# A change to a kernel

A Trainium2 kernel in raw Bass. Each change is traced through the code before it is run; then its result is given, and at the end why.

## The inputs

From the reference program:

~~~python
kernel_name = 'mk_decoder_preln_d1_seqx_r8_217c9c'
~~~

The reference program's inputs, by name, type and shape:

~~~text
x: float32 [64, 128, 128]
ctx_1024: float32 [64, 77, 128]
mask_BxSxS2_if1: int32 [64, 128, 77]
L0_attn_Wq: float32 [128, 128]
L0_attn_Wk: float32 [128, 128]
L0_attn_Wv: float32 [128, 128]
L0_attn_Wff: float32 [128, 128]
L0_attn_bff: float32 [128]
L0_xattn_Wq: float32 [128, 128]
L0_xattn_bq: float32 [128]
L0_xattn_Wk: float32 [128, 128]
L0_xattn_bk: float32 [128]
L0_xattn_Wv: float32 [128, 128]
L0_xattn_bv: float32 [128]
L0_xattn_Wo: float32 [128, 128]
L0_xattn_bo: float32 [128]
L0_ffn_Wp: float32 [128, 128]
L0_ffn_sim_matrix: float32 [8, 128]
L0_ffn_temperature: float32 []
L0_ffn_W1: float32 [8, 128, 512]
L0_ffn_b1: float32 [8, 512]
L0_ffn_W2: float32 [8, 512, 128]
L0_ffn_b2: float32 [8, 128]
~~~

## The kernel

This version passes the check below. Parts that the changes do not touch are left out, as marked.

~~~python
import concourse.bass as bass
from concourse import mybir
from contextlib import ExitStack
from math import exp, prod
F32 = mybir.dt.float32
F32R = mybir.dt.float32r
BF16 = mybir.dt.bfloat16
I32 = mybir.dt.int32
U32 = mybir.dt.uint32
ALU = mybir.AluOpType
ACT = mybir.ActivationFunctionType
AX = mybir.AxisListType
B, S, D = 64, 128, 128
# ... lines 14 to 16 left out
NS = 4
NB = B // NS
T = NS * S
# ... lines 20 to 24 left out
HG = H // NG
GP = 64
KM = GP + KS + 3
# ... lines 28 to 59 left out
STAGES = (7, EARLY_BLOCKS, 13, 15, NB)
WITHIN = (22, 29, 33, 37, NT)
NSTAGE = len(STAGES) - 1
LATE_N = NT - EARLY
PIECES = ((0, 2), (2, 4), (4, 6), (6, 7), (7, 9), (9, 11), (11, 13), (13, 15), (15, 16))
TAIL = 7
ADD_FROM = 24
NX = 4
DEEP_FROM = 8
AHEAD_FROM = EARLY + 1
OUT_AFTER = {29: 0, 31: 1, 33: 2, 35: 3, 37: 4, 38: 5}
# ... lines 71 to 78 stand in the diff
        self.sem, self.per, self.base = sem, per, base
    def val(self, block, k=None):
        return block * self.per + (self.base + (self.per if k is None else k))
def program(nc, x, ctx_in, mask, Wq, Wk, Wv, Wff, bff, xWq, xbq, xWk, xbk, xWv, xbv, xWo, xbo,
            Wp, WpT, sim, temp, W12, out):
    ctx = ExitStack()
    with ctx:
        place_of = {}
        def sb(name, shape, dt=F32):
            tile = ctx.enter_context(nc.sbuf_tensor(name, shape, dt))
            place_of[name] = nc.sbuf_base - prod(shape[1:]) * (2 if dt == BF16 else 4)
# ... lines 90 to 92 left out
        def sem(name, per=1):
# ... lines 94 to 96 left out
        x_v = x.rearrange("(n s) p d -> n p s d", s=NS)
# ... lines 98 to 102 left out
        stk = {n: [dram(f"stk_{n}{i}", [3, D, cols], BF16) for i in range(2)]
               for n, cols in (("q", T), ("k", T), ("cq", T), ("ck", TC))}
# ... lines 105 to 109 left out
        w_q, w_k, w_v, w_ff = (sb(n, [128, 128]) for n in ("w_q", "w_k", "w_v", "w_ff"))
# ... lines 111 to 124 left out
        qkbig = sb("qkbig", [128, 4 * HG * T], BF16)
        cbig = sb("cbig", [128, 2 * H * (TC + T)], BF16)
# ... lines 127 to 130 left out
        xin, xagain = sa("xin", [128, NS, D]), sa("xagain", [128, NS, D])
        cin = sa("cin", [SC, NS, D])
        mk = sa("mk", [SC, NS, S], I32)
        mbT = sa("mbT", [SC, T], BF16)
        xres, x2, x3 = (sa(n, [128, NS, D]) for n in ("xres", "x2", "x3"))
        x2res = pair("x2res", [128, NS, D])
        xn = {n: sa(f"xn_{n}", [128, NS, D]) for n in ("1", "2")}
        xnT = {n: sa(f"xnT_{n}", [128, T]) for n in ("1", "2", "3")}
# ... lines 139 to 144 left out
        parts = {n: sa(f"parts_{n}", [128, 3, T], BF16) for n in ("q", "k", "cq")}
        parts["ck"] = sa("parts_ck", [128, 3, TC], BF16)
        parts["m"] = parts["cm"] = sa("parts_m", [3 * H, T], BF16)
        place = {n: (2, 1, 0) if n in ("k", "ck") else (0, 1, 2) for n in parts}
        rest = {n: sa(f"rest_{n}", [128, T]) for n in ("q", "k")}
        rest["cq"] = rest["q"]
        rest["ck"] = sa("rest_ck", [128, TC])
        def stacks(tile, at, rows, heads, cols):
            return [tile[0:rows, at + i * heads * cols:at + (i + 1) * heads * cols].rearrange("p (h t) -> p h t", h=heads)
                    for i in range(2)]
        qs, ks = stacks(qkbig, 0, KM, HG, T), stacks(qkbig, 2 * HG * T, KM, HG, T)
        cks, cqs = stacks(cbig, 0, CR, H, TC), stacks(cbig, 2 * H * TC, CR, H, T)
# ... lines 157 to 159 left out
        probs = [sa(f"probs{i}", [128, T]) for i in range(4)]
        oT = dict.fromkeys("sc", sa("oT", [128, NO, T]))
        rden = {n: sa(f"rden_{n}", [128, NS, H]) for n in ("s", "c")}
        on = dict.fromkeys("sc", sa("on", [128, NS, H, DH]))
        onT = dict.fromkeys("sc", sa("onT", [128, T]))
# ... lines 165 to 187 left out
        xh, xl = ([over(f"{n}{i}", old) for i, old in enumerate(olds)] for n, olds in (("xh", ("xnT_1", "xin")), ("xl", ("xn_1", "rest_k"))))
# ... lines 189 to 200 left out
        def piece_of(m):
            lo, hi = PIECES[m]
            return slice(4 * lo, 4 * hi), slice(lo * T, hi * T), 4 * (hi - lo)
        const_in = sem("const_in")
# ... lines 205 to 209 left out
        x_in, c_in, mk_in = sem("x_in", 16), sem("c_in", 16), sem("mk_in", 16)
# ... lines 211 to 215 left out
        ln_ok = {n: sem(f"ln{n}_ok", NS) for n in "123"}
        ONE = ("x1T", "x2T", "x3T", "cT", "q", "k", "v", "cq", "ck", "cv", "m", "cm", "onT_s", "onT_c",
               "y_s", "y_c", "pj0", "pj1", "rank")
        filled = {n: sem(f"{n}_filled") for n in ONE}
        drained = {n: sem(f"{n}_drained") for n in ONE}
# ... lines 221 to 224 left out
        part2 = {n: sem(f"{n}_part2") for n in part1}
        part3 = {n: sem(f"{n}_part3") for n in part1}
        split = {n: sem(f"{n}_split", 4) for n in ("m", "cm")}
        dumped = {n: sem(f"{n}_dumped", 16) for n in ("q", "k", "cq", "ck")}
# ... lines 229 to 258 left out
        y12_in = [follow(s, 32) for s in (x_in, xa_in)]
# ... lines 260 to 262 left out
        CONSTS = [(w_q, Wq), (w_k, Wk), (w_v, Wv), (w_ff, Wff), (cw_q, xWq), (cw_k, xWk), (cw_v, xWv), (cw_o, xWo),
# ... lines 264 to 268 left out
        widths = dict(cnt=E, need=E, full=E, seg=32, segs0=32, segs1=32, starts=17, skips=16, over=16, levels=E * 5 + 1,
                      snap=E * NSTAGE, tls=E, ends=E, pre=E, rest_rows=E, base_i=E, cum=E * E,
                      more=E * (B * S // TS), past=EARLY * 16, red=LATE_N, iota2=LATE_N, row_base=LATE_N, tab_f=2 * NT)
        at = {n: sum(list(widths.values())[:k]) for k, n in enumerate(widths)}
        scrap = sb("scrap", [128, sum(widths.values())])
        (cnt, need, full, seg, segs0, segs1, starts, skips, over_n, levels, snap, tls, ends, pre, rest_rows, base_i, cum, more, past,
         red, iota2, row_base, tab_f) = (scrap[:, at[n]:at[n] + w] for n, w in widths.items())
# ... lines 276 to 281 left out
        seg_l, segs0_l, segs1_l = (over(f"{n}_l", "probs3", 0, F32, (128, 512))[:, 64 * k:64 * k + 64]
                                   for k, n in enumerate(("seg", "segs0", "segs1")))
        need_l, starts_l, skips_l = (over(f"{n}_l", "probs3", 0, F32, (128, 512))[:, 192 + 48 * k:240 + 48 * k]
                                     for k, n in enumerate(("need", "starts", "skips")))
        bv_x = scrap[:, 0:128]
        below = sb("below", [128, E, E])
        def out_bank(b, k):
            return 1 - k if b == NB - 1 else k
        def gate_bank(b):
            return 1 if b == NB - 1 else 0
        def gate_of(t):
# ... lines 293 to 300 stand in the diff
            return max((j for j in range(i) if buffer_of(j) == buffer_of(i)), default=None)
        def hi32(ap):
            return ap.bitcast(F32)
        def stage_of(m):
            return STAGES.index(min(b for b in STAGES if b >= PIECES[m][1]))
        def results_of(m, k):
            c, rows, n = piece_of(m)
            return y12_d[k * B * S + rows.start:k * B * S + rows.stop].rearrange("(p c) d -> p c d", c=n)
        def written(engine, m):
            upto = WITHIN[stage_of(m)]
            for k in range(NY):
# ... lines 312 to 315 left out
        def on_(b):
            return not isinstance(b, int) or 0 <= b < NB
        def steps(engine, body, after={}):
# ... lines 319 to 322 left out
        def wait_block(engine, s, b, k=None):
            if on_(b):
                engine.wait_ge(s.sem, s.val(b, k))
# ... lines 326 to 328 left out
        with nc.Block() as block:
            @block.sync
            def _(sp):
                def constants():
                    for dst, src in CONSTS[::2]:
                        sp.dma_start(dst[:], src).then_inc(const_in.sem, 16)
                    sp.wait_ge(ident_ok.sem, 7)
                    for b in range(2):
                        for g in range(NG):
                            ones_under(ks[b], GP * g + KS, slice(0, HG))
                        if b == 0:
                            sp.wait_ge(ln_ok["1"].sem, ln_ok["1"].val(0))
                            sp.dma_start(xin[:], x_v[1]).then_inc(x_in.sem, 16)
# ... lines 342 to 344 left out
                def dump(n, b):
                    sp.wait_ge(part3[n].sem, part3[n].val(b))
                    sp.dma_start(stk[n][b % 2].rearrange("c r t -> r c t"), parts[n][:]).then_inc(dumped[n].sem, 16)
# ... lines 348 to 351 left out
                def stack(n, b, dst):
                    sp.wait_ge(dumped[n].sem, dumped[n].val(b))
# ... lines 354 to 359 left out
                def stack_cross(n, b, dst):
                    sp.wait_ge(dumped[n].sem, dumped[n].val(b))
                    for place, skip in RUNS:
                        left = 3 - skip
                        some = slice(0, left) if n == "cq" else slice(skip, 3)
                        row, view = SC + DH * place, stk[n][b % 2][some].rearrange("c (i g j) t -> g (c i) j t", i=DH, g=NG)
                        for g in range(NG):
                            sp.dma_start(dst[row:row + DH * left, g * HG:(g + 1) * HG, :], view[g]).then_inc(stacked[n].sem, 16)
                def fold(b, dst):
                    sp.wait_ge(drained["m"].sem, drained["m"].val(b))
                    for c in range(3):
# ... lines 371 to 377 stand in the diff
                            if (n, t) != ("ck", 1):
                                stack_cross(n, t - 1, dst[1 - par])
                    if on_(t):
                        wait_block(sp, mb_ok, t - 1)
                        sp.dma_start(mk[:], mask_v[t]).then_inc(mk_in.sem, 16)
                    if on_(t - 3):
                        sp.wait_ge(drained["y_c"].sem, drained["y_c"].val(t - 3))
                        sp.dma_start(x3_v[t - 3], x3[:]).then_inc(x3_st.sem, 16)
                    if on_(t + 2):
                        dump("q", t + 2)
                        dump("k", t + 2)
                    if on_(t):
# ... lines 390 to 398 stand in the diff
                        for n, dst in (("q", qs), ("k", ks)):
                            wait_block(sp, st_f["s"], t)
                            stack(n, t + 2, dst[par])
                    if on_(t + 1):
                        if t + 1 >= FOLDS_ACT:
                            fold(t + 1, qs[1 - par])
                        wait_block(sp, filled["cT"], t)
# ... lines 406 to 411 stand in the diff
                    if t == 0:
                        stack_cross("ck", 0, cks[0])
                    if on_(t):
                        dump("cq", t)
                    if t in BURSTS:
                        for i in range(BURSTS[t][1], BURSTS[t][1] + 2):
                            load(i)
                def load(i):
                    if i == 0:
                        sp.wait_ge(tab_ok.sem, 1)
# ... lines 422 to 499 left out
            def _(pool):
# ... lines 501 to 521 left out
                def power(n, b):
                    pool.wait_ge(ln_st[n].sem, ln_st[n].val(b))
                    wait_block(pool, ln_ok[n], b - 1)
                    nc.gpsimd.tensor_scalar(lnve[n][:], lnmv[n][:, :, 1], LN_EPS, None, ALU.add).then_inc(ln_rs[n].sem, 1)
                    nc.gpsimd.tensor_scalar(lnnm[n][:], lnmv[n][:, :, 0], -1.0, None, ALU.mult).then_inc(ln_rs[n].sem, 1)
                    pool.wait_ge(ln_rs[n].sem, ln_rs[n].val(b, 2))
                    nc.gpsimd.tensor_tensor(out=lnrs[n][:], in0=lnve[n][:], in1=mhalf[:], op=ALU.pow)\
                        .then_inc(ln_rs[n].sem, 1)
                    pool.wait_ge(ln_rs[n].sem, ln_rs[n].val(b))
                    nc.gpsimd.tensor_tensor(out=lnnm[n][:], in0=lnnm[n][:], in1=lnrs[n][:], op=ALU.mult)\
                        .then_inc(ln_nm[n].sem, 1)
# ... lines 533 to 550 left out
                def third(n, b):
                    pool.wait_ge(part2[n].sem, part2[n].val(b))
                    nc.gpsimd.tensor_tensor(out=parts[n][:, place[n][2], :], in0=rest[n][:], in1=parts[n][:, 1, :],
                                            op=ALU.subtract).then_inc(part3[n].sem, 1)
                def twin(b, row):
                    pool.wait_ge(ln_ok["3"].sem, ln_ok["3"].val(b))
                    nc.gpsimd.tensor_copy(row[:, :, 1, 0:D], row[:, :, 0, 0:D]).then_inc(twin_ok.sem, 1)
                    nc.gpsimd.iota(row[:, :, :, D].bitcast(I32), pattern=[[S, NS], [B * S, 2]], base=b * T, channel_multiplier=1)\
# ... lines 559 to 599 left out
                def body(t, par):
# ... lines 601 to 610 left out
                    if on_(t - 1):
                        if t == 1:
                            pool.wait_ge(gate_set.sem, 7)
                        wait_block(pool, drained["y_c"], t - 3)
                        pool.wait_ge(drained["y_s"].sem, drained["y_s"].val(t - 1))
                        residual(x2res[1 - par], x2, bo_b, x2res_ok)
                    if t < NB and on_(t - 4):
                        enlist(t - 4, 1, "s", 6)
                    if on_(t - 3):
                        power("3", t - 3)
                    if t < NB and on_(t - 4):
# ... lines 622 to 642 stand in the diff
                        lo, hi = BURSTS[t]
                        for i in range(lo, hi):
                            rows(t - 4, 4 * (i - lo), 4 * (i - lo) + 4, i)
                        result_rows(t)
                    elif on_(t - 3):
# ... lines 648 to 654 stand in the diff
                    if on_(t):
                        wait_block(pool, mask_ok, t - 1)
                        pool.wait_ge(mk_in.sem, mk_in.val(t))
                        pool.nop(nofuse=True)
                        nc.gpsimd.tensor_scalar(out=mbT[:].rearrange("k (s p) -> k s p", s=NS), in0=mk[:], scalar1=0.0,
# ... lines 660 to 665 stand in the diff
                        .then_inc(preset["ck"].sem, 1)
                def first_places():
                    pool.wait_ge(ident_ok.sem, 9)
                    places(0)
                def numbers():
                    pool.wait_ge(const_in.sem, 16 * len(CONSTS))
                    pool.wait_ge(gate_set.sem, 4)
                    nc.gpsimd.tensor_tensor(out=sim_rn[:], in0=sim_ss[:], in1=mhalf[0:E, 0:1], op=ALU.pow)\
                        .then_inc(iotas.sem, 1)
                    nc.gpsimd.iota(iota_r[:], pattern=[[REGION, E]], base=0, channel_multiplier=0,
                                   allow_small_or_imprecise_dtypes=True).then_inc(iotas.sem, 1)
# ... lines 677 to 707 left out
                for i in range(LATE, NT):
# ... lines 709 to 711 left out
                    if i == 5:
                        rows(NB - 2, 4, 6, i)
                        power("3", NB - 1)
# ... lines 715 to 739 left out
            def _(act):
                for dst, src in CONSTS[1::2]:
                    act.dma_start(dst[:], src).then_inc(const_in.sem, 16)
                def evac(dst, n, b, bank, cols=T, rows=128):
                    act.wait_ge(filled[n].sem, filled[n].val(b))
                    nc.scalar.activation(dst, wb[bank][0:rows, 0:cols], ACT.Copy).then_inc(drained[n].sem, 1)
                def first(n, b, bias=None):
                    p = parts[n]
                    act.wait_ge(filled[n].sem, filled[n].val(b))
                    src = wb[BANK[n]][0:p.shape[0], 0:p.shape[2]]
                    if bias is None:
                        i = nc.scalar.activation(p[:, place[n][0], :], src, ACT.Copy)
                    else:
                        i = nc.scalar.activation(p[:, place[n][0], :], src, ACT.Identity, bias=bias[:, 0:1])
                    i.then_inc(part1[n].sem, 1)
                def fold(b, dst):
                    act.wait_ge(drained["cm"].sem, drained["cm"].val(b))
                    for c in range(3):
                        act.dma_start(dst[CS + c:CS + c + 1, :, :], parts["cm"][H * c:H * (c + 1), :]).then_inc(stacked["cm"].sem, 16)
                def first_folds(b, dst):
                    act.wait_ge(drained["m"].sem, drained["m"].val(b))
                    for c in range(3):
                        for g in range(NG):
                            row, head = GP * g + KS + c, H * c + HG * g
                            act.dma_start(dst[row:row + 1, :, :], parts["m"][head:head + HG, :]).then_inc(stacked["m"].sem, 16)
                def second(n, b):
                    act.wait_ge(drained[n].sem, drained[n].val(b))
                    nc.scalar.activation(parts[n][:, 1, :], rest[n][:], ACT.Copy).then_inc(part2[n].sem, 1)
                def normalise(n, b, src, s):
                    if s == 0:
                        act.wait_ge(ln_nm[n].sem, ln_nm[n].val(b))
                    to = xrow[b % 2][:, s, 0, 0:D] if n == "3" else xn[n][:, s, :]
                    nc.scalar.activation(to, src[:, s, :], ACT.Identity, bias=lnnm[n][:, s:s + 1],
                                         scale=lnrs[n][:, s:s + 1]).then_inc(ln_ok[n].sem, 1)
# ... lines 774 to 780 left out
                            nc.scalar.activation(probs[e % 4][0:rows], sc_a[e % 2][0:rows], ACT.Exp, scale=scale)\
                                .then_inc(exp_ok[n].sem, 1)
                            if e == 11:
                                out_T(n, b, 0)
                        between(u)
                    if on_(b):
                        out_T(n, b, 1)
                def out_T(n, b, k):
                    act.wait_ge(pv_ok[n].sem, pv_ok[n].val(b, 8 * k + 8))
                    nc.scalar.activation(oT[n][:, k, :], pv[k][:], ACT.Copy).then_inc(oT_ok[n].sem, 1)
                def body(t, par):
# ... lines 792 to 800 stand in the diff
                            evac(parts["cm"][:], "cm", t - 2, 0, rows=3 * H)
                        if u == (5 if t < NB else 7) and on_(t - 1):
                            if t == 1:
                                act.wait_ge(preset["cv"].sem, 4)
                            act.wait_ge(filled["cv"].sem, filled["cv"].val(t - 1))
                            nc.scalar.activation(in_pair(cvaug[1 - par])[0:SC, :, :, 0:DH],
                                                 wb[0][0:SC, :].rearrange("p (q g i) -> p q g i", g=NG, i=DH),
                                                 ACT.Copy).then_inc(drained["cv"].sem, 1)
                        if u == 7 and t < NB and on_(t - 2):
# ... lines 810 to 834 stand in the diff
                        if 0 <= u < 0 + NS and on_(t - 3) and t <= NB:
                            norm3(t - 3, u)
                        if u == 4 and on_(t):
                            evac(onT["s"][:], "onT_s", t, 1)
                        if u == gate_of(t)["turned"] and on_(t - 3):
# ... lines 840 to 858 stand in the diff
                            context_queries(t, u - 15)
                        if t in OPENED and u == OPENED[t][1] + 1:
                            high(OPENED[t][0])
                            if t == NB + 1:
                                split_w(LATE)
                    attend("s", t, 128, float(D) ** -0.5, in_x)
                    if t in BURSTS:
                        burst(*BURSTS[t])
                    attend("c", t - 2, SC, float(DH) ** -0.5, in_y)
                    if on_(t) and t > 0:
                        second("cq", t)
# ... lines 870 to 875 stand in the diff
                    if k == 2:
                        first("cq", b, bq_c)
                    if b == 0 and k == 4:
                        second("cq", b)
                def turned(b):
                    evac(xnT["3"][:], "x3T", b, gate_bank(b))
                def squares(b, half):
                    n = f"pj{half}"
                    act.wait_ge(filled[n].sem, filled[n].val(b))
                    for k in range(2):
                        s, a = 2 * half + k, (D + E) * k
# ... lines 887 to 895 left out
                def norm3(b, s):
# ... lines 897 to 900 left out
                    normalise("3", b, x3, s)
# ... lines 902 to 948 left out
                def last_block(i, c):
                    b = NB - 1
                    if (i, c) == (4, 0):
                        evac(onT["c"][:], "onT_c", b, 1)
# ... lines 953 to 971 left out
            def _(dve):
# ... lines 973 to 983 left out
                def stats(n, b, src):
                    wait_block(dve, ln_nm[n], b - 1)
                    for s in range(NS):
                        i = nc.vector.bn_stats(lnst[n][:, s, :], src[:, s, :])
                    i.then_inc(ln_st[n].sem, 1)
                    dve.wait_ge(ln_st[n].sem, ln_st[n].val(b, 1))
                    dve.nop(nofuse=True)
                    for s in range(NS):
                        i = nc.vector.bn_aggr(lnmv[n][:, s, :], lnst[n][:, s, :])
                    i.then_inc(ln_st[n].sem, 1)
                def remainder(n, b, bias=None):
                    p, r = parts[n], rest[n]
                    dve.wait_ge(part1[n].sem, part1[n].val(b))
                    src = wb[BANK[n]][0:p.shape[0], 0:p.shape[2]]
                    if bias is None:
                        i = nc.vector.tensor_tensor(out=r[:], in0=src, in1=p[:, place[n][0], :], op=ALU.subtract)
                    else:
                        i = nc.vector.scalar_tensor_tensor(out=r[:], in0=src, scalar=bias[:, 0:1], in1=p[:, place[n][0], :],
                                                           op0=ALU.add, op1=ALU.subtract)
                    i.then_inc(drained[n].sem, 1)
# ... lines 1004 to 1060 left out
                def weigh(b):
# ... lines 1062 to 1064 left out
                    dve.wait_ge(ln_ok["3"].sem, ln_ok["3"].val(b))
# ... lines 1066 to 1089 left out
                def masks(b, dst, k):
# ... lines 1091 to 1095 left out
                    nc.vector.tensor_copy(dst[0:SC, k * n:(k + 1) * n, :], mbT[:].unsqueeze(1).broadcast_to([SC, n, T]))\
                        .then_inc(mask_ok.sem, 1)
                def body(t, par):
                    def in_x(u):
                        if u < NO and on_(t - 3):
                            divide("c", t - 3, u)
                        if u in MASKS and on_(t - 1):
                            masks(t - 1, cqs[1 - par], MASKS.index(u))
                        if u == 6 and on_(t - 3):
                            wait_block(dve, x3_st, t - 4)
                            add_residual("c", t - 3, x2res[1 - par], x3)
# ... lines 1107 to 1121 stand in the diff
                        if u < NO and on_(t):
                            divide("s", t, u)
                        if u == 6 and on_(t):
                            wait_block(dve, x2res_ok, t - 1)
# ... lines 1126 to 1132 stand in the diff
                            choose(t - 3)
                        if u == gate_of(t)["mark"] and on_(t - 3):
                            mark(t - 3)
                        if u == gate_of(t)["weigh"] and on_(t - 3):
                            weigh(t - 3)
                        if u == gate_of(t)["route"] and on_(t - 3):
                            route(t - 3)
                        if u == 18 and on_(t) and t > 0:
                            wait_block(dve, part3["q"], t + 2)
                            remainder("cq", t, bq_c)
                        if t - 3 == EARLY_BLOCKS - 1 and u == 17:
# ... lines 1144 to 1152 left out
                            split_both(LATE)
                        if t == NB + 1 and u == 17:
                            divide("c", NB - 1, 0)
                        if u == 3 and t in BURSTS:
                            result(BURSTS[t][1] - 1)
                    def in_x_too(u):
                        in_x(u)
                        if t - 3 == EARLY_BLOCKS and 0 < u < 10:
                            early_table(u)
                        if u == 2 and t in BURSTS:
                            split_both(BURSTS[t][0])
# ... lines 1164 to 1169 stand in the diff
                    maxima("cm", t - 1, SC, in_y)
                def low(i):
                    dve.wait_ge(xh_ok.sem, xh_ok.val(i))
                    nc.vector.tensor_tensor(out=xl[i % 2], in0=x_bank[:], in1=hi32(xh[i % 2]), op=ALU.subtract)\
                        .then_inc(xl_ok.sem, 1)
                def split_w(i):
                    dve.wait_ge(w_in[i % NW].sem, w_in[i % NW].val(i // NW))
                    if i >= NY:
                        dve.wait_ge(yT_ok.sem, yT_ok.val(i - NY))
                    nc.vector.tensor_copy(bias[i % NY][:], wraw[i % NW][:, F + FC * D:F + FC * D + FC + 1]).then_inc(bias_ok.sem, 1)
                    dve.wait_ge(wh_ok.sem, wh_ok.val(i))
# ... lines 1181 to 1190 left out
                def split_both(i):
                    if i == 0:
                        dve.wait_ge(dumped["cq"].sem, dumped["cq"].val(NB - 1))
# ... lines 1194 to 1266 left out
                def steps_between(out, first):
                    n = out.shape[1]
                    step(nc.vector.tensor_tensor(out=out, in0=first[:, 1:n + 1], in1=first[:, 0:n], op=ALU.subtract))
# ... lines 1270 to 1409 left out
                def gate():
                    dve.wait_ge(const_in.sem, 16 * len(CONSTS))
# ... lines 1412 to 1439 left out
                def last_block(i, c):
# ... lines 1441 to 1446 left out
                    if (i, c) == (4, 3):
                        stats("3", b, x3)
# ... lines 1449 to 1471 left out
            def _(pe):
# ... lines 1473 to 1479 left out
                def transposes(n, b, bank, pieces, rows):
                    claim(bank, n, b)
                    for j, src in enumerate(pieces):
                        w = src.shape[0]
                        i = nc.tensor.transpose(wb[bank][0:rows, j * w:(j + 1) * w], src, ident[0:w, 0:w])
                    i.then_inc(filled[n].sem, 1)
                def product(n, b, lhsT, rhs, cols):
                    claim(BANK[n], n, b)
                    nc.tensor.matmul(wb[BANK[n]][:, 0:cols], lhsT, rhs, start=True, stop=True).then_inc(filled[n].sem, 1)
# ... lines 1489 to 1527 left out
                    i.then_inc(pv_ok[n].sem, 1)
                def beside(attn, maxi, between):
                    for u in range(STEPS):
                        if maxi and u < UNITS:
                            scores(maxi[0], maxi[1], u, *maxi[2:])
                        if attn:
                            n, b, qst, kst, va, cols, last = attn
                            if LEAD <= u < UNITS + LEAD:
                                shifted(n, b, u - LEAD, qst, kst, cols)
                            if u >= LEAD + 2 and u % 2 == 0:
                                values(n, b, u - LEAD - 3, va, last)
# ... lines 1539 to 1544 stand in the diff
                        transposes("x2T", b, 1, [xn["2"][:, s, :] for s in range(NS)], 128)
                    if k == 2:
                        pe.wait_ge(drained["x2T"].sem, drained["x2T"].val(b))
                        product("cq", b, cw_q[:], xnT["2"][:], T)
                def maxima_T(n, b):
                    claim(BANK[n], n, b)
                    pe.wait_ge(split[n].sem, split[n].val(b))
                    for s in range(NS):
                        i = nc.tensor.matmul(wb[BANK[n]][0:3 * H, s * S:(s + 1) * S],
                                             third_m[:, s].rearrange("p c h -> p (c h)"), identb[:], start=True, stop=True)
                    i.then_inc(filled[n].sem, 1)
# ... lines 1556 to 1570 left out
                def body(t, par):
                    def in_x(u):
                        if u < NO and on_(t - 3):
                            outputs_T("c", t - 3, u)
                        if u == 3 and on_(t - 3):
                            divided_T("c", t - 3)
                        if u == 4 and t >= NB and on_(t - 2):
                            maxima_T("cm", t - 2)
                        if u == (4 if t < NB else 6) and on_(t - 1):
                            by_token("cv", t - 1, 0, cT, cw_v[:], D, SC)
                        if u == 5 and on_(t - 3):
                            project("c", t - 3, cw_o)
                        if u == 6 and t < NB and on_(t - 2):
# ... lines 1584 to 1605 stand in the diff
                        if u == 3 and on_(t):
                            divided_T("s", t)
                        if u == gate_of(t)["turn"] and on_(t - 3):
                            turn3(t - 3)
                        if u == 5 and on_(t):
                            project("s", t, w_ff)
                        if u == 6 and on_(t + 1) and t >= FOLDS_ACT - 1:
# ... lines 1613 to 1620 stand in the diff
                            count_before(t - 3)
                        if t in OPENED and u == OPENED[t][1]:
                            front(OPENED[t][0])
                        if t == NB + 1 and u == 16:
                            outputs_T("c", NB - 1, 0)
                        if u == 2 and t in BURSTS:
                            back(BURSTS[t][1] - 1)
                    if t == -1:
                        for u in range(STEPS):
                            in_x(u)
                    attn = maxi = None
                    wait_block(pe, max_ok["cm"], t - 2)
                    if on_(t):
                        pe.wait_ge(drained["v"].sem, drained["v"].val(t))
                        pe.wait_ge(stacked["m"].sem, stacked["m"].val(t))
                        attn = ("s", t, qs[par], ks[par], vaug[par], S, ("c", t - 3))
                    if on_(t + 1):
# ... lines 1638 to 1641 left out
                        maxi = ("m", t + 1, qs[1 - par], ks[1 - par], S)
# ... lines 1643 to 1651 left out
                    if on_(t + 1) and t < FOLDS_ACT - 1:
# ... lines 1653 to 1676 left out
                def turn3(b):
                    pe.wait_ge(ln_ok["3"].sem, ln_ok["3"].val(b))
                    transposes("x3T", b, gate_bank(b), [xrow[b % 2][:, s, 0, 0:D] for s in range(NS)], 128)
                def gate_scores(b, half):
# ... lines 1681 to 1683 left out
                    for k in range(2):
                        s = 2 * half + k
                        i = nc.tensor.matmul(wb[half][:, (D + E) * k:(D + E) * (k + 1)], xnT["3"][:, s * S:(s + 1) * S],
# ... lines 1687 to 1732 left out
                def rest(i, c):
# ... lines 1734 to 1737 left out
                def tile(i, before, behind, between=None):
# ... lines 1739 to 1743 left out
                    if before is not None:
                        down(before, 2)
                        rest(before, 2)
# ... lines 1747 to 1749 left out
                    if before is not None:
                        down(before, 3)
                        rest(before, 3)
# ... lines 1753 to 1761 left out
                    rest(i, 0)
# ... lines 1763 to 1765 left out
                    rest(i, 1)
                def last_half(i):
                    for c in (2, 3):
                        down(i, c)
                        rest(i, c)
# ... lines 1771 to 1797 left out
def kernel(x, ctx_1024, mask_BxSxS2_if1, L0_attn_Wq, L0_attn_Wk, L0_attn_Wv, L0_attn_Wff, L0_attn_bff, L0_xattn_Wq,
# ... lines 1799 to 1810 left out
    arrays = {
        "x": a(x), "ctx": a(ctx_1024), "mask": a(mask_BxSxS2_if1).transpose(0, 2, 1),
        "Wq": a(L0_attn_Wq).T[:, by_place], "Wk": a(L0_attn_Wk).T[:, by_place], "Wv": a(L0_attn_Wv).T[:, by_slot],
        "Wff": a(L0_attn_Wff).T[by_slot], "bff": a(L0_attn_bff),
        "xWq": a(L0_xattn_Wq).T[:, by_place], "xbq": a(L0_xattn_bq)[by_place],
        "xWk": a(L0_xattn_Wk).T[:, by_place], "xbk": a(L0_xattn_bk)[by_place],
        "xWv": a(L0_xattn_Wv).T[:, by_slot], "xbv": a(L0_xattn_bv)[by_slot], "xWo": a(L0_xattn_Wo).T[by_slot], "xbo": a(L0_xattn_bo),
        "Wp": a(L0_ffn_Wp), "WpT": a(L0_ffn_Wp).T, "sim": a(L0_ffn_sim_matrix),
# ... lines 1819 to 1831 left out
~~~

## The check

Each version is built for the chip and then run in the instruction-level simulator with its race detector on. The run must end, and the outputs must be finite and agree with the reference within bounds. A version can fail by a data race, a semaphore race, a deadlock, NaN or inf, wrong values, a read of memory that it has not written, or a refusal by the build. The simulator fills memory that was never written with NaN and refuses most reads of bytes that still belong to an earlier tile.

## Change 1, to the kernel above

~~~diff
--- before.py
+++ after.py
@@ -71,8 +71,9 @@
 GATE = dict(turn=4, turned=5, scores=(8, 9), squares=(8, 9), choose=12, mark=13, odds=14, count=15, weigh=15, route=16)
 LAST_GATE = dict(turn=0, turned=1, scores=(2, 5), squares=(3, 6), choose=9, mark=10, odds=11, count=11, weigh=12, route=12)
 SELF = dict(turn=8, q=10, k=13)
-FIRST_SELF = dict(turn=5, q=7, k=10)
+CROSS_SELF = dict(turn=4, q=6, k=9)
 FOLDS_ACT = 3
+NONE = -9
 OPENED = {NB - 1: (0, 17), NB: (2, 17), NB + 1: (4, 13)}
 class Steps:
     def __init__(self, sem, per, base=0):
@@ -293,8 +294,14 @@
             return LAST_GATE if t == NB + 1 else GATE
         def buffer_of(i):
             return i % 2 if i < DEEP_FROM else i % NX
-        def self_of(t):
-            return FIRST_SELF if t == 0 else SELF
+        def v_step(t):
+            return 2 if t in (-1, 0) else 12
+        def self_block(t, cross):
+            if cross:
+                return t + 3 if t in (-1, 0) else NONE
+            return NONE if t in (0, 1) else t + 2
+        def self_steps(cross):
+            return CROSS_SELF if cross else SELF
         def of_tiles(i):
             return buffer_of(i), sum(buffer_of(j) == buffer_of(i) for j in range(i))
         def before_in_buffer(i):
@@ -371,7 +378,12 @@
                         for g in range(NG):
                             row, head = GP * g + KS + c, H * c + HG * g
                             sp.dma_start(dst[row:row + 1, :, :], parts["m"][head:head + HG, :]).then_inc(stacked["m"].sem, 16)
+                def next_input(b):
+                    wait_block(sp, ln_ok["1"], b - 1)
+                    sp.dma_start(xin[:], x_v[b]).then_inc(x_in.sem, 16)
                 def body(t, par):
+                    if t == -1:
+                        next_input(2)
                     if on_(t - 1):
                         for n, dst in (("ck", cks), ("cq", cqs)):
                             wait_block(sp, st_f["c"], t - 3)
@@ -390,9 +402,8 @@
                         wait_block(sp, stacked["ck"], t - 1)
                         sp.nop(nofuse=True)
                         dump("ck", t)
-                    if on_(t + 3) and t + 3 != 1:
-                        wait_block(sp, ln_ok["1"], t + 2)
-                        sp.dma_start(xin[:], x_v[t + 3]).then_inc(x_in.sem, 16)
+                    if on_(t + 3) and t + 3 not in (1, 2, 3):
+                        next_input(t + 3)
                     if on_(t + 2):
                         if t + 2 == 1:
                             sp.wait_ge(max_f["m"].sem, max_f["m"].val(0, 1))
@@ -406,6 +417,9 @@
                         sp.dma_start(cin[:], ctx_v[t + 1]).then_inc(c_in.sem, 16)
                         wait_block(sp, xres_ok, t)
                         sp.dma_start(xagain[:], x_v[t + 1]).then_inc(xa_in.sem, 16)
+                        if t == -1:
+                            fold(0, qs[0])
+                            next_input(3)
                     if t == NB - 1:
                         load(0)
                         load(1)
@@ -622,21 +636,27 @@
                         enlist(t - 4, 2, "s", 11)
                     if t == 1:
                         third("cq", 0)
-                    if on_(t + 2):
+                    if on_(self_block(t, False)):
                         third("q", t + 2)
                     if on_(t):
                         third("ck", t)
-                    if on_(t + 2):
-                        pool.wait_ge(drained["k"].sem, drained["k"].val(t + 2))
-                        nc.gpsimd.tensor_copy(parts["k"][:, 1, :], rest["k"][:]).then_inc(part2["k"].sem, 1)
-                        third("k", t + 2)
+                    if on_(self_block(t, False)):
+                        keys(t + 2)
+                    if t in (-1, 0):
+                        power("1", t + 3)
                     if on_(t + 1):
                         shares("m", t + 1)
+                    if on_(self_block(t, True)):
+                        third("q", t + 3)
+                    if t == -1:
+                        keys(2)
                     if t < NB and on_(t - 4):
                         enlist(t - 4, 3, "c", 2)
                         enlist(t - 4, 4, "c", 5)
                     if on_(t):
                         power("2", t)
+                    if t == 0:
+                        keys(3)
                     if t < NB and on_(t - 4):
                         enlist(t - 4, 5, "c", 9)
                     if t in BURSTS:
@@ -648,7 +668,7 @@
                         norms(t - 3)
                     if t < NB and on_(t - 4):
                         enlist(t - 4, 6, "c", 12)
-                    if on_(t + 3):
+                    if on_(t + 3) and t not in (-1, 0):
                         power("1", t + 3)
                     if t < NB and on_(t - 4):
                         enlist(t - 4, 7, "c", 15)
@@ -660,6 +680,10 @@
                                                 scalar2=MASKED, op0=ALU.is_equal, op1=ALU.mult).then_inc(mb_ok.sem, 1)
                         if t > 0:
                             third("cq", t)
+                def keys(b):
+                    pool.wait_ge(drained["k"].sem, drained["k"].val(b))
+                    nc.gpsimd.tensor_copy(parts["k"][:, 1, :], rest["k"][:]).then_inc(part2["k"].sem, 1)
+                    third("k", b)
                 def places(i):
                     nc.gpsimd.tensor_copy(cks[i][0:SC].rearrange("p h (s k) -> p (h s) k", k=SC),
                                           identb[0:SC, 0:SC].unsqueeze(1).broadcast_to([SC, H * NS, SC]))\
@@ -792,9 +816,10 @@
                     def in_x(u):
                         if t == 1:
                             context_queries(0, u - 1)
-                        at = 0 if t == 0 else 2
-                        if at <= u < at + NS and on_(t + 2):
-                            normalise("1", t + 2, xin, u - at)
+                        if 2 <= u < 2 + NS and on_(self_block(t, False)):
+                            normalise("1", t + 2, xin, u - 2)
+                        if t == 0 and 10 <= u < 10 + NS:
+                            normalise("1", 3, xin, u - 10)
                         if u == 4 and on_(t - 3):
                             evac(onT["c"][:], "onT_c", t - 3, 1)
                         if u == 5 and t >= NB and on_(t - 2):
@@ -810,25 +835,14 @@
                             evac(parts["cm"][:], "cm", t - 2, 0, rows=3 * H)
                         if u == (8 if t < NB else 6) and on_(t - 2):
                             fold(t - 2, cqs[par])
-                        if u == self_of(t)["turn"] and on_(t + 2):
-                            evac(xnT["1"][:], "x1T", t + 2, 0)
                         if u == 9 and on_(t):
                             evac(cT[:], "cT", t, 1, TC)
                         if u == 10 and t == -2:
                             act.wait_ge(const_in.sem, 16 * len(CONSTS))
-                        if u == self_of(t)["q"] and on_(t + 2):
-                            if t + 2 >= 1:
-                                act.wait_ge(dumped["q"].sem, dumped["q"].val(t + 1))
-                            first("q", t + 2)
+                        projections(self_block(t, False), False, u)
                         if u == 11 and on_(t):
                             wait_block(act, dumped["ck"], t - 1)
                             first("ck", t, bk_c)
-                        if u == self_of(t)["q"] + 2 and on_(t + 2):
-                            second("q", t + 2)
-                        if u == self_of(t)["k"] and on_(t + 2):
-                            if t + 2 >= 1:
-                                act.wait_ge(dumped["k"].sem, dumped["k"].val(t + 1))
-                            first("k", t + 2)
                         if u == 13 and on_(t):
                             second("ck", t)
                     def in_y(u):
@@ -840,19 +854,23 @@
                             turned(t - 3)
                         if u == (7 if t >= FOLDS_ACT - 1 else 0) and on_(t + 1):
                             evac(parts["m"][:], "m", t + 1, 0, rows=3 * H)
-                        if u == 0 and on_(t + 1) and t + 1 < FOLDS_ACT:
+                        if u == 0 and 0 < t + 1 < FOLDS_ACT:
                             first_folds(t + 1, qs[1 - par])
+                        if t == -1 and u == 1:
+                            for s in range(NS):
+                                normalise("1", 2, xin, s)
                         if u in gate_of(t)["squares"] and on_(t - 3):
                             squares(t - 3, gate_of(t)["squares"].index(u))
                         if 10 <= u < 10 + NS and on_(t):
                             normalise("2", t, x2, u - 10)
-                        if u == 13 and on_(t + 2):
+                        if u == v_step(t) + 1 and on_(t + 2):
                             if t + 2 == 0:
                                 act.wait_ge(preset["v"].sem, 4)
                             act.wait_ge(filled["v"].sem, filled["v"].val(t + 2))
                             nc.scalar.activation(in_pair(vaug[par])[:, :, :, 0:DH],
                                                  wb[0][:].rearrange("p (q g i) -> p q g i", g=NG, i=DH),
                                                  ACT.Copy).then_inc(drained["v"].sem, 1)
+                        projections(self_block(t, True), True, u)
                         if u == gate_of(t)["odds"] and on_(t - 3):
                             odds(t - 3)
                         if on_(t) and t > 0:
@@ -870,6 +888,20 @@
                     if t in BURSTS or t + 1 in BURSTS:
                         if t <= NB:
                             split_w(OPENED[t][0])
+                def projections(b, cross, u):
+                    at = self_steps(cross)
+                    if u == at["turn"] and on_(b):
+                        evac(xnT["1"][:], "x1T", b, 0)
+                    if u == at["q"] and on_(b):
+                        if b >= 1:
+                            act.wait_ge(dumped["q"].sem, dumped["q"].val(b - 1))
+                        first("q", b)
+                    if u == at["q"] + 2 and on_(b):
+                        second("q", b)
+                    if u == at["k"] and on_(b):
+                        if b >= 1:
+                            act.wait_ge(dumped["k"].sem, dumped["k"].val(b - 1))
+                        first("k", b)
                 def context_queries(b, k):
                     if k == 0:
                         evac(xnT["2"][:], "x2T", b, 1)
@@ -1107,15 +1139,18 @@
                         if u == 7 and on_(t - 3):
                             stats("3", t - 3, x3)
                         if t == 1 and u == 4:
-                            wait_block(dve, part3["q"], 2)
+                            wait_block(dve, part3["q"], 3)
                             remainder("cq", 0, bq_c)
-                        if u == self_of(t)["q"] + 1 and on_(t + 2):
+                        if t == 0 and u == 3:
+                            dve.wait_ge(x_in.sem, x_in.val(3))
+                            stats("1", 3, xin)
+                        if u == SELF["q"] + 1 and on_(self_block(t, False)):
                             wait_block(dve, part3["cq"], t - 1)
                             remainder("q", t + 2)
                         if u == 12 and on_(t):
                             wait_block(dve, part3["ck"], t - 1)
                             remainder("ck", t, bk_c)
-                        if u == self_of(t)["k"] + 1 and on_(t + 2):
+                        if u == SELF["k"] + 1 and on_(self_block(t, False)):
                             wait_block(dve, part3["k"], t + 1)
                             remainder("k", t + 2)
                     def in_y(u):
@@ -1126,7 +1161,12 @@
                             add_residual("s", t, xres, x2)
                         if u == 7 and on_(t):
                             stats("2", t, x2)
-                        if u == 10 and on_(t + 3):
+                        if u == CROSS_SELF["q"] + 1 and on_(self_block(t, True)):
+                            remainder("q", t + 3)
+                        if u == CROSS_SELF["k"] + 1 and on_(self_block(t, True)):
+                            wait_block(dve, part3["k"], t + 2)
+                            remainder("k", t + 3)
+                        if u == 10 and on_(t + 3) and t not in (-1, 0):
                             dve.wait_ge(x_in.sem, x_in.val(t + 3))
                             stats("1", t + 3, xin)
                         if u == gate_of(t)["choose"] and on_(t - 3):
@@ -1164,6 +1204,8 @@
                     if t == -1:
                         for u in range(STEPS):
                             in_x(u)
+                        dve.wait_ge(x_in.sem, x_in.val(2))
+                        stats("1", 2, xin)
                     maxima("m", t + 1, S, in_x_too if t != -1 else None)
                     if t in BURSTS:
                         burst(*BURSTS[t])
@@ -1539,6 +1581,18 @@
                                 values(n, b, u - LEAD - 2, va, last)
                         if between is not None:
                             between(u)
+                def projections(b, cross, u):
+                    at = self_steps(cross)
+                    if u == at["turn"] and on_(b):
+                        pe.wait_ge(ln_ok["1"].sem, ln_ok["1"].val(b))
+                        transposes("x1T", b, 0, [xn["1"][:, s, :] for s in range(NS)], 128)
+                    if u == at["q"] and on_(b):
+                        pe.wait_ge(drained["x1T"].sem, drained["x1T"].val(b))
+                        if b == 0:
+                            pe.wait_ge(const_in.sem, 16 * len(CONSTS))
+                        product("q", b, w_q[:], xnT["1"][:], T)
+                    if u == at["k"] and on_(b):
+                        product("k", b, w_k[:], xnT["1"][:], T)
                 def context_queries(b, k):
                     if k == 0:
                         pe.wait_ge(ln_ok["2"].sem, ln_ok["2"].val(b))
@@ -1584,22 +1638,13 @@
                             maxima_T("cm", t - 2)
                         if t == 1:
                             context_queries(0, u)
-                        if u == self_of(t)["turn"] and on_(t + 2):
-                            pe.wait_ge(ln_ok["1"].sem, ln_ok["1"].val(t + 2))
-                            transposes("x1T", t + 2, 0, [xn["1"][:, s, :] for s in range(NS)], 128)
                         if u == 9 and on_(t):
                             pe.wait_ge(c_in.sem, c_in.val(t))
                             transposes("cT", t, 1, [cin[:, s, :] for s in range(NS)], 128)
-                        if u == self_of(t)["q"] and on_(t + 2):
-                            pe.wait_ge(drained["x1T"].sem, drained["x1T"].val(t + 2))
-                            if t == -2:
-                                pe.wait_ge(const_in.sem, 16 * len(CONSTS))
-                            product("q", t + 2, w_q[:], xnT["1"][:], T)
                         if u == 11 and on_(t):
                             pe.wait_ge(drained["cT"].sem, drained["cT"].val(t))
                             product("ck", t, cw_k[:], cT[:], TC)
-                        if u == self_of(t)["k"] and on_(t + 2):
-                            product("k", t + 2, w_k[:], xnT["1"][:], T)
+                        projections(self_block(t, False), False, u)
                     def in_y(u):
                         if u < NO and on_(t):
                             outputs_T("s", t, u)
@@ -1613,8 +1658,9 @@
                             maxima_T("m", t + 1)
                         if u in gate_of(t)["scores"] and on_(t - 3):
                             gate_scores(t - 3, gate_of(t)["scores"].index(u))
-                        if u == 12 and on_(t + 2):
+                        if u == v_step(t) and on_(t + 2):
                             by_token("v", t + 2, 0, xnT["1"], w_v[:], D, S)
+                        projections(self_block(t, True), True, u)
                         if on_(t) and t > 0:
                             context_queries(t, u - 14)
                         if u == gate_of(t)["count"] and on_(t - 3):
~~~

### Trace

1. The diff, in order.
   - Constants: FIRST_SELF goes. CROSS_SELF (turn 4, q 6, k 9) and NONE = -9 come.
   - Helpers `v_step`, `self_block` and `self_steps` replace `self_of`.
   - SP: `next_input(2)` opens body(-1). `fold(0, qs[0])` and `next_input(3)` close it. The general xin load skips blocks 1, 2, 3 (xin, x_in, stacked["m"]).
   - Pool: `keys(b)` is factored out. `power("1", t+3)` moves up for t = -1 and 0. `third("q", t+3)`, `keys(2)` and `keys(3)` are placed later.
   - ACT: normalise of block 2 at in_y(1) of t = -1, and of block 3 at in_x(10..13) of t = 0. The projections move to a helper, the v evacuation moves to `v_step + 1`, and the block 0 fold is removed.
   - DVE: stats of blocks 2 and 3 move, the remainders for q and k split into two places, and the part3["q"] wait becomes 3.
   - PE: `projections` helper; v at `v_step`.

2. Block coverage. `self_block(t, False)` gives 0, 1, NONE, NONE, 4 for t = -2..2. `self_block(t, True)` gives 2 at t = -1 and 3 at t = 0. `on_(-9)` is false, so each block is projected once, in rising order.

3. Does v read the right xnT["1"]? At t = -1, `by_token("v", 1, ...)` runs at in_y(2), before x1T of block 2 at in_y(4). At t = 0, v of block 2 runs at in_y(2), before block 3 is turned. At t = 1, v of block 3 runs at in_y(12), before block 4 is turned at t = 2. PE issues these in program order, and ACT's evac waits on `filled["x1T"]`. The values are right.

4. xin. `next_input(2)` waits ln_ok["1"] for block 1, whose normalise is in_x(2..5) of t = -1, with stats and power at t = -2. `next_input(3)` waits for block 2. `next_input(4)` at t = 1 waits for block 3. No load overwrites an unread xin, since the normalise itself follows stats through ln_nm.

5. fold(0) on SP waits `drained["m"].val(0)`, which ACT raises at in_y(0) of t = -1. stacked["m"] then has increments from SP for block 0 and from ACT for block 1. ACT's block 1 DMAs wait drained m 1, which depends on PE's `maxima_T("m", 1)`. PE waits `stacked["m"].val(0)` before the t = 0 attention, and the block 1 maxima come after that wait. The two sets of increments stay apart.

6. At t = -1, can block 2 reach its normalise? Pool issues `third("q", 1)`, `keys(1)`, then `power("1", 2)`. The first two depend on in_x steps of ACT and DVE at t = -1. `third("ck", t)` is skipped, because on_(-1) is false. DVE's `stats("1", 2, xin)` follows its in_x steps. ACT reaches `normalise("1", 2, xin, s)` at in_y(1), after all of in_x, so no circle forms in this trip.

7. rest["q"]. The new `remainder("q", 2)` has no part3 wait of its own. It waits `part1["q"]` for block 2. ACT's first("q", 2) waits `dumped["q"].val(1)`, and SP's dump waits `part3["q"].val(1)`, so the old reader is finished. Block 3 closes the same way through dumped q 2. The cq 0 remainder waits part3 q 3, the latest user.

8. The same trip at t = 0 is different, because on_(0) is true. Pool's printed order after the change is:
   - `if on_(t): third("ck", t)`
   - keys, skipped because self_block(0, False) is NONE
   - `if t in (-1, 0): power("1", t + 3)`, which is power("1", 3)
   - `shares("m", 1)`, and so on.

   What does third("ck", 0) need? It opens with `pool.wait_ge(part2[n].sem, part2[n].val(b))`, so part2["ck"] must be 1. For ck that increment is in ACT's `second`: `nc.scalar.activation(parts[n][:, 1, :], rest[n][:], ACT.Copy).then_inc(part2[n].sem, 1)`. The printed call for block 0 is in ACT's in_x: `if u == 13 and on_(t): second("ck", t)`, with `first("ck", t, bk_c)` at u == 11.

9. What does ACT need before in_x(11) and in_x(13) at t = 0? The new line is `if t == 0 and 10 <= u < 10 + NS: normalise("1", 3, xin, u - 10)`. At u = 10 the slice is s = 0, so normalise executes `act.wait_ge(ln_nm[n].sem, ln_nm[n].val(b))` for n = "1", b = 3. With one increment per block that is value 4. Blocks 0, 1 and 2 supply 3. The fourth is the last instruction of Pool's power("1", 3).

10. Could the fourth increment come from elsewhere? The later Pool call is now `if on_(t + 3) and t not in (-1, 0)`, so at t = 0 it is off. At t = -1 power handles block 2. The only power("1", 3) printed is the one behind third("ck", 0). The left-out Pool lines stand before or after these and cannot reorder them.

11. The circle, then:
    - ACT at in_x(10) waits ln_nm["1"] >= 4.
    - Pool would raise it in power("1", 3), but Pool waits part2["ck"] >= 1 first.
    - ACT would raise part2["ck"] at in_x(13), three steps after its own wait. Even part1["ck"], at in_x(11), lies behind it.

    Each engine's stream issues its waits in program order, and the PSUM page of the Trainium skill describes the ScalarE and GpSimdE queues as strict FIFO, so neither can pass its wait. Before the change, block 2's power ran at the end of t = -1, and its normalise at in_x(0..3) of t = 0 met no ck dependence.

12. Does something else fail earlier? DVE's in_x(3) of t = 0 has x_in for block 3 from `next_input(3)`, so stats do run. xn["1"] for block 2 is rewritten only after ACT has evacuated x1T of block 1. DRAM stk_q0 is rewritten by the block 2 dump only after PE waited for stacked q 0 ahead of the maxima of block 0. The bank claims are in left-out lines, but the printed users keep an order of v, x1T, q, k. No operand breaks an engine rule and no space grows.

13. Forecast: t = -2 and t = -1 complete. At t = 0, ACT and Pool then block on each other through ln_nm["1"] and part2["ck"]. This holds on every schedule, since it rests only on program order in two streams. DVE, PE and SP drain behind them and stop. Nothing found elsewhere comes first, so a deadlock is expected.

Verdict before the run: it deadlocks (chance of passing: 3 in 100).

### Result

The version deadlocked.

~~~text
DeadlockException: Deadlock detected!
simulate(): machine quiescent with 50 timeline(s) still parked — deadlock:
  core 0 I-13051: parked on SemWait { wait: SyncWait { sync_type: semaphore, id: 201, ant_name: Some("exp_s_ok"), wait_mode: sem_ge_imm, wait_value: Some(11), wait_reg: None }, receive_overhead_ns: 29 }
  core 0 I-172: parked on SemWait { wait: SyncWait { sync_type: semaphore, id: 182, ant_name: Some("ck_part3"), wait_mode: sem_ge_imm, wait_value: Some(1), wait_reg: None 
~~~

## Trying a fix

Step 11 found it. The printed park on `ck_part3` at 1 fits SP's `dump("ck", 0)`, behind that circle; `exp_s_ok` at 11 is short of ACT's stopped steps. The message is cut there. Pool must run `power("1", 3)` ahead of `third("ck", 0)`.

~~~diff
--- before.py
+++ after.py
@@ -639,10 +639,10 @@
                     if on_(self_block(t, False)):
                         third("q", t + 2)
+                    if t in (-1, 0):
+                        power("1", t + 3)
                     if on_(t):
                         third("ck", t)
                     if on_(self_block(t, False)):
                         keys(t + 2)
-                    if t in (-1, 0):
-                        power("1", t + 3)
                     if on_(t + 1):
                         shares("m", t + 1)
~~~

At t = 0 `power("1", 3)` now needs only the statistics of DVE's in_x(3) and block 2's `ln_ok`, so ACT passes in_x(10) and reaches `second("ck", 0)`. At t = -1 the call moves ahead of `keys(1)`; DVE's `stats("1", 2, xin)` needs nothing from `keys(1)`, so no new circle forms. No count or space changes. The cross-phase projections of block 3 run for the first time, and left-out bank claims could hide a fault there. Chance of passing: 83 in 100.

The patched version passed the check.

The pass confirms that moving the power call ahead of `third("ck", 0)` cures the circle; the patched version was not run on a chip. Only t = 0 needs it: at t = -1, where `third("ck", t)` is skipped, the same edit also holds `keys(1)` behind `power("1", 2)`. The reading of `exp_s_ok` leans on left-out lines of `attend`. The early projections stay.

## Why change 1 failed

The deciding rule, from the code, is that each engine meets its waits in program order. The original kernel had the same Pool order, with `power("1", 3)` behind `third("ck", 0)`, but ACT normalised block 3 at t = 1, after its `second("ck", 0)`. The Trainium skill's page "Debugging Trainium Hangs" lists unsatisfiable semaphore waits as a cause of hangs, so a chip would hang too (not run).

The trace in hindsight. The forecast was right. Steps 8 to 11 decided it and hold. The value 4 in step 9 assumes one increment per block in the left-out `ln_nm` declaration, though `power` shows one increment. Step 12 leaned on left-out PE waits for the `stk_q0` reuse and on left-out bank claims. The pass of the patched version leaves steps 3 to 5, 7 and 12 without a simulator failure, but settles nothing about the chip. Step 6 reads a Pool order at `t = -1` that the patch changed, so that pass did not run it.

To carry over. When a normalise or other consumer moves to an earlier step of one engine, list the waits its producer's engine meets before the producing instruction. Check that none needs, directly or through other engines, a later step of the consumer's engine. Do the same when a producer moves to a later step.
